# A change to a kernel

A Trainium2 kernel in raw Bass. Each change is traced through the code before it is run; then its result is given, and at the end why.

## The inputs

From the reference program:

~~~python
kernel_name = 'mk_recurrent_d1_jaxref_r4_863e00'
~~~

The reference program's inputs, by name, type and shape:

~~~text
L0_attn_src: float32 [4, 2048, 256]
L0_attn_Wq: float32 [256, 1024]
L0_attn_bq: float32 [1024]
L0_attn_Wk: float32 [256, 1024]
L0_attn_bk: float32 [1024]
L0_attn_Wv: float32 [256, 1024]
L0_attn_bv: float32 [1024]
L0_attn_Wo: float32 [1024, 256]
L0_attn_bo: float32 [256]
L0_attn_W1: float32 [256, 1024]
L0_attn_b1: float32 [1024]
L0_attn_W2: float32 [1024, 256]
L0_attn_b2: float32 [256]
L0_attn_g1: float32 [256]
L0_attn_be1: float32 [256]
L0_attn_g2: float32 [256]
L0_attn_be2: float32 [256]
L0_ffn_w_gate: float32 [704, 256]
L0_ffn_w_up: float32 [704, 256]
L0_ffn_w_down: float32 [256, 704]
~~~

## The kernel

This version passes the check below. Parts that the changes do not touch are left out, as marked.

~~~python
import numpy as np
import concourse.bass as bass
from concourse import mybir
from contextlib import ExitStack
F32 = mybir.dt.float32
F32R = mybir.dt.float32r
ALU = mybir.AluOpType
ACT = mybir.ActivationFunctionType
AX = mybir.AxisListType
NT = 64
NG = NT // 4
D = 256
NB = 4
# ... lines 14 to 18 left out
DEN_EPS = 1e-6
HALF = 352
# ... lines 21 to 24 left out
SIGNALS = (
    "A_xT", "A_k", "A_G", "A_bvwo", "A_wT", "A_ksm", "A_kv", "A_M",
    "A_wsh", "A_wTh", "A_xTh", "A_Kh", "A_xh", "A_e", "A_qc", "A_gt0", "A_mh",
# ... lines 28 to 40 stand in the diff
        self.e, self.seen = e, {}
    def wait_ge(self, sem, n):
        if n > self.seen.get(sem.name, 0):
            self.seen[sem.name] = n
            self.e.wait_ge(sem, n)
def f(ap):
    return ap.bitcast(F32)
def bcast(v, n):
    return v.unsqueeze(0).broadcast_to([128, n])
def mm3(e, outp, lh, ll, rh, rl, start, stop, check=False):
    e.matmul(outp, lh, rh, start=start, stop=False, skip_group_check=check)
    e.matmul(outp, lh, rl, start=False, stop=False, skip_group_check=check)
    return e.matmul(outp, ll, rh, start=False, stop=stop, skip_group_check=check)
def gate_up_rows():
    rows = []
    for s in range(4):
        lo, r = (s // 2) * HALF, 0
        while r < HALF:
            at = s * HALF + r
# ... lines 60 to 63 left out
def build(nc, src, Wq, bq, Wk, bk, Wv, bv, Wo, bo, W1, b1, W2, b2, g1, be1, g2, be2,
# ... lines 65 to 68 left out
    ks_dram = nc.dram_tensor("ks_scratch", [NB, 128, 256], F32, kind="Internal").ap()
    ctx = ExitStack()
    with ctx:
        S = {n: ctx.enter_context(nc.semaphore("s_" + n)) for n in SIGNALS}
        def pb(name, cols):
            return ctx.enter_context(nc.psum_tensor(name, [128, cols], F32))
        QH, AC, GU = pb("QH", 1024), pb("AC", 1024), pb("GU", 1024)
        TT, DN = pb("TT", 512), pb("DN", 512)
        def sb(name, shape, dt=F32, scope=ctx):
            return scope.enter_context(nc.sbuf_tensor(name, shape, dt))
        wqh, wql = sb("wqh", [128, 2, 1024], F32R), sb("wql", [128, 2, 1024], F32R)
        w1h, w1l = sb("w1h", [128, 2, 1024], F32R), sb("w1l", [128, 2, 1024], F32R)
        w2h, w2l = sb("w2h", [128, 8, D], F32R), sb("w2l", [128, 8, D], F32R)
# ... lines 82 to 88 stand in the diff
        nhalf = sb("nhalf", [128, 4])
        mv = sb("mv", [128, NT, 2])
        rstd = sb("rstd", [128, NT])
        A = ExitStack()
        wkh, wkl = sb("wkh", [128, 2, 1024], F32R, A), sb("wkl", [128, 2, 1024], F32R, A)
        bk1 = sb("bk1", [128, 1024], F32, A)
        Ex = sb("ex", [128, 1024], F32, A)
        wv_s, wo_s = sb("wv_s", [128, 2, 1024], F32, A), sb("wo_s", [128, 8, D], F32, A)
        bvwo = sb("bvwo", [128, 8, D], F32, A)
        bvc = sb("bvc", [128, 8], F32, A)
# ... lines 99 to 107 left out
        X = [sb(f"xa{i}", [128, 4, D], F32, A) for i in range(2)]
        U = [sb(f"u{i}", [128, 1024], F32, A) for i in range(2)]
        kacc = sb("kacc", [128, 1024], F32, A)
        Kh, Kl = sb("kh", [128, 1024], F32R, A), sb("kl", [128, 1024], F32R, A)
        xth = [sb(f"xth{i}", [128, 2, D], F32R, A) for i in range(2)]
        xtl = [sb(f"xtl{i}", [128, 2, D], F32R, A) for i in range(2)]
        xnh = [sb(f"xnh{i}", [128, D], F32R, A) for i in range(2)]
        xnl = [sb(f"xnl{i}", [128, D], F32R, A) for i in range(2)]
        bst = sb("bst", [128, 4, 6], F32, A)
# ... lines 117 to 123 stand in the diff
        Xb = [sb(f"xb{i}", [128, 4, D]) for i in range(2)]
        XN = sb("XN", [128, 4, D])
# ... lines 126 to 140 stand in the diff
        bs, mvb = sb("bs", [128, 4, 6]), sb("mvb", [128, 4, 2])
        vt, rsb = sb("vt", [128, 4]), sb("rsb", [128, 4])
        xTh, xTl = sb("xTh", [128, 2, 512], F32R), sb("xTl", [128, 2, 512], F32R)
        RH = [sb(f"rh{i}", [128, 512], F32R) for i in range(4)]
        RL = [sb(f"rl{i}", [128, 512], F32R) for i in range(4)]
        hqh, hql = sb("hqh", [128, 6, 128], F32R), sb("hql", [128, 6, 128], F32R)
# ... lines 147 to 186 left out
        def end_of_a(w):
# ... lines 188 to 194 left out
            w.wait_ge(S["A_ks"], 5 * NB)
            w.wait_ge(S["A_gt0"], NB)
            w.wait_ge(S["A_gt1"], NB)
            w.wait_ge(S["A_xl"], NT)
# ... lines 199 to 204 stand in the diff
            return XN[:, 2 * pr:2 * pr + 2, :].rearrange("p t d -> p (t d)")
# ... lines 206 to 211 left out
        def gu_bank(i, hf):
            return QH if (i % 4, hf) in GQ_PLACE else GU
# ... lines 214 to 217 left out
        def hh_done(i, hf):
            return 8 * (i // 4) + HU_ORDER.index((i % 4, hf)) + 1
        block = ctx.enter_context(nc.Block())
        @block.sync
        def _(e):
# ... lines 223 to 235 left out
            e.dma_start(bqc[:], bq.rearrange("(j p) -> p j", p=128), allow_slow_non_contiguous=True).then_inc(S["vec"], 16)
            e.dma_start(b1c[:], b1.rearrange("(j p) -> p j", p=128), allow_slow_non_contiguous=True).then_inc(S["vec"], 16)
# ... lines 238 to 243 left out
            for i in range(NT + 2):
# ... lines 245 to 251 stand in the diff
                    w.wait_ge(S["A_ml"], 4 * b + r + 1)
# ... lines 253 to 287 left out
                e.dma_start(Xb[g % 2][:], src_t[g]).then_inc(S[f"x{g % 2}"], 16)
# ... lines 289 to 318 stand in the diff
                    store(g - 1)
# ... lines 320 to 325 left out
        def _(e):
            w = Waits(e)
            def turn_x(pr):
# ... lines 329 to 345 left out
                for kt in range(2):
                    for t in range(2):
                        last = e.transpose(TT[:, kt * 256 + t * 128:kt * 256 + (t + 1) * 128],
                                           X[g % 2][:, t0 + t, kt * 128:(kt + 1) * 128], ident[:])
                last.then_inc(S["A_xT"], 1)
            def k_tile(i):
# ... lines 352 to 357 left out
                for half in range(2):
                    c = half * 512
                    w.wait_ge(S["A_u"], 2 * (i - 1) + half + 1)
                    for kt in range(2):
                        last = mm3(e, QH[:, c:c + 512], h[:, kt, o:o + 128], l[:, kt, o:o + 128],
                                   wkh[:, kt, c:c + 512], wkl[:, kt, c:c + 512], kt == 0, kt == 1)
                    last.then_inc(S["A_k"], 1)
            def g_tile(i):
# ... lines 366 to 372 left out
                for half in range(2):
# ... lines 374 to 376 left out
                    for kt, bank in ((0, AC), (1, GU)):
                        last = mm3(e, bank[:, c:c + 512], xnh[i % 2][:, kt * 128:(kt + 1) * 128],
# ... lines 379 to 381 left out
            def bv_wo(r):
# ... lines 383 to 385 left out
                for j in (2 * r, 2 * r + 1):
                    last = e.matmul(DN[:, (j % 2) * D:(j % 2 + 1) * D], kvt[:, j, :], wo_s[:, j, :], start=True, stop=True)
                last.then_inc(S["A_bvwo"], 1)
            def turn_w(n):
# ... lines 390 to 396 left out
                for i, t in enumerate(tiles):
                    last = e.transpose(DN[0:rows, i * 128:(i + 1) * 128], t, ident[:])
                last.then_inc(S["A_wT"], 1)
            def k_sums(b):
# ... lines 401 to 409 left out
                for j in range(8):
                    last = e.matmul(DN[:, 2 * j:2 * j + 2], kacc[:, j * 128:(j + 1) * 128], ones[:], start=True, stop=True)
                last.then_inc(S["A_ksm"], 1)
            def kv_map(b):
# ... lines 414 to 417 left out
                for hf, bank in ((0, TT), (1, DN)):
# ... lines 419 to 421 left out
                    for j in range(4 * hf, 4 * hf + 4):
                        for kt in range(2):
                            last = e.matmul(bank[:, (j % 4) * 128:(j % 4 + 1) * 128], wv_s[:, kt, j * 128:(j + 1) * 128],
                                            gt[:, kt, j * 128:(j + 1) * 128], start=(kt == 0), stop=(kt == 1))
                    last.then_inc(S["A_kv"], 1)
            def m_map(b, r):
                bank = (TT, DN)[r % 2]
# ... lines 429 to 434 left out
                for j in (2 * r, 2 * r + 1):
                    last = e.matmul(bank[:, (j % 2) * D:(j % 2 + 1) * D], kvt[:, j, :], wo_s[:, j, :], start=True, stop=True)
# ... lines 437 to 459 left out
            def turn_xn(g, pr):
# ... lines 461 to 468 left out
                for kt in range(2):
                    for t in range(2):
                        last = e.transpose(turn_dst(o, kt, t), turn_src(XN, pr, kt, t), ident[:])
                last.then_inc(S["xnT"], 1)
            def turn_xq(g, pr):
                w.wait_ge(S["xqp"], 2 * (2 * g + pr) + 2)
                w.wait_ge(S["guG"], 6 * g + (2 if pr else 0) + (1 if pr else 0))
                w.wait_ge(S["guQ"], 2 * g + (1 if pr else 0))
                if pr == 0:
                    w.wait_ge(S["hTh0"], 4 * g - 1)
                    w.wait_ge(S["hTl0"], 4 * g - 1)
                    w.wait_ge(S["x1Th"], 2 * g)
                    w.wait_ge(S["x1Tl"], 2 * g)
                else:
                    w.wait_ge(S["xnTh"], 2 * g + 2)
                    w.wait_ge(S["xnTl"], 2 * g + 2)
                    w.wait_ge(S["hTh0"], 4 * g)
                    w.wait_ge(S["hTl0"], 4 * g)
                x = xa[:].rearrange("p (t d) -> p t d", t=2)
                for kt in range(2):
                    for t in range(2):
                        last = e.transpose(turn_dst(TT, kt, t), turn_src(x, 0, kt, t), ident[:])
                last.then_inc(S["xqT"], 1)
            def proj(j, wh, wl):
                for kt in range(2):
                    last = mm3(e, QH[:, (j % 2) * 512:(j % 2 + 1) * 512], wh[:, kt, j * 128:(j + 1) * 128],
                               wl[:, kt, j * 128:(j + 1) * 128], xTh[:, kt, :], xTl[:, kt, :], kt == 0, kt == 1)
                return last
            def q_proj(g, j):
                w.wait_ge(S["xnTh"], 2 * g + 2)
                w.wait_ge(S["xnTl"], 2 * g + 2)
                w.wait_ge(S["A_wsh"], 2)
                w.wait_ge(S["A_wsl"], WSL[1])
                if j >= 2:
                    w.wait_ge(S["Q"], 8 * g + j - 1)
# ... lines 504 to 532 stand in the diff
                               RL[j % 4][:, t * 128:(t + 1) * 128], wh[:, j, :], wl[:, j, :],
                               j == 0 and t % 2 == 0, j == 7, True)
                return last
            def at_step(g, j):
                w.wait_ge(S["zh"], 8 * g + j + 1)
                w.wait_ge(S["zl"], 8 * g + j + 1)
                w.wait_ge(S["mld"], 48 * (g // 4 + 1))
                w.wait_ge(S["dc"], g + 1)
                acc(j, Mh, Ml).then_inc(S["at"], 1)
            def f_step(g, j):
                w.wait_ge(S["geh"], 8 * g + j + 1)
                w.wait_ge(S["gelv" if j % 2 else "gelp"], 4 * g + j // 2 + 1)
# ... lines 545 to 547 left out
                acc(j, w2h, w2l).then_inc(S["f"], 1)
# ... lines 549 to 557 stand in the diff
                for kt in range(2):
                    for t in range(2):
                        last = e.transpose(turn_dst(o, kt, t), turn_src(x1[g % 2], pr, kt, t), ident[:])
                last.then_inc(S["x1T"], 1)
            def h_proj(g, j):
                w.wait_ge(S["x1Th"], 2 * g + 2)
# ... lines 564 to 572 stand in the diff
                o, bank = (t % 2) * 128, gu_bank(i, hf)
                w.wait_ge(S["xqTh"], 2 * g + t // 2 + 1)
                w.wait_ge(S["xqTl"], 2 * g + t // 2 + 1)
                w.wait_ge(S["A_wTh"], 6)
                w.wait_ge(S["A_wTl"], 6)
                if (t, hf) == (1, 1):
                    w.wait_ge(S["Q"], 8 * g + 8)
                elif (t, hf) == (2, 1):
                    w.wait_ge(S["hh"], hh_done(4 * g + 1, 1))
                elif (t, hf) == (0, 1):
                    w.wait_ge(S["hh"], hh_done(4 * g - 1, 1) if g else 0)
# ... lines 584 to 586 left out
                for part in range(2):
                    c = hf * 704 + part * HALF
                    for kt in range(2):
                        last = mm3(e, bank[:, part * 512:part * 512 + HALF], xqh[:, kt, o:o + 128], xql[:, kt, o:o + 128],
                                   wgh[:, kt, c:c + HALF], wgl[:, kt, c:c + HALF], kt == 0, kt == 1)
                last.then_inc(gu_done(i, hf)[0], 1)
            def turn_h(i, hf):
                o = (TT, DN)[hf]
                g, t = i // 4, i % 4
                w.wait_ge(S["hqp"], 2 * i + 2)
                w.wait_ge(S["hb0"], 3)
                w.wait_ge(S["dw"], i)
                if hf == 0:
                    if t == 0:
# ... lines 601 to 607 stand in the diff
                    else:
                        w.wait_ge(S["x1Th"], 2 * g + 2)
                        w.wait_ge(S["x1Tl"], 2 * g + 2)
                        if g + 1 < NG:
                            w.wait_ge(S["xnTh"], 2 * g + 4)
                            w.wait_ge(S["xnTl"], 2 * g + 4)
# ... lines 614 to 620 stand in the diff
                last.then_inc(S["hT1" if hf else "hT0"], 1)
            def down(i):
                g, t = i // 4, i % 4
                w.wait_ge(S["hTh0"], i + 1)
                w.wait_ge(S["hTl0"], i + 1)
                w.wait_ge(S["hTh1"], i + 1)
                w.wait_ge(S["hTl1"], i + 1)
# ... lines 628 to 634 stand in the diff
                               wdh[0:rows, k, :], wdl[0:rows, k, :], k == 0, k == 5)
                last.then_inc(S["dw"], 1)
            turn_xq(0, 0)
            turn_xn(0, 0)
            turn_xn(0, 1)
            for g in range(NG):
# ... lines 641 to 648 left out
                    f_step(g - 1, 7)
# ... lines 650 to 682 stand in the diff
                turn_h(b, 0)
# ... lines 684 to 710 left out
        def _(e):
# ... lines 712 to 791 left out
                    split_w(split_at[i])
# ... lines 793 to 798 stand in the diff
                if j >= 2:
                    w.wait_ge(S["Q"], 8 * g + j - 1)
# ... lines 801 to 823 stand in the diff
                if j >= 2:
# ... lines 825 to 831 stand in the diff
                if j >= 4:
                    w.wait_ge(S["f"], 8 * g + j - 3)
                else:
                    w.wait_ge(S["at"], 8 * g + j + 5)
                ring_hi(j, EG[j % 2][:], "geh")
            def h_hi(i, hf):
                o = (TT, DN)[hf]
                w.wait_ge(S["hT1" if hf else "hT0"], i + 1)
                w.wait_ge(S["dw"], i)
                e.activation(hqh[:, 3 * hf:3 * hf + 3, :], o[:, 0:384].rearrange("p (k n) -> p k n", n=128),
                             ACT.Copy).then_inc(S["hTh1" if hf else "hTh0"], 1)
# ... lines 843 to 857 left out
            def x_abs(g, pr):
# ... lines 859 to 861 left out
                w.wait_ge(S["hqv"], 6 * (4 * g - 1 if pr == 0 else 4 * g))
                e.activation(HC[:, 0:512], xa[:], ACT.Abs, scale=GRID_MUL).then_inc(S["xqc"], 1)
            def xq_hi(g, pr):
                n = 2 * g + pr
                w.wait_ge(S["xqT"], n + 1)
                e.activation(xqh[:], pair(TT[:]), ACT.Copy).then_inc(S["xqTh"], 1)
            def xn_hi(g, pr):
                w.wait_ge(S["xnT"], 2 * g + pr + 1)
                e.activation(xTh[:, :, pr * 256:(pr + 1) * 256], pair((QH[:, 0:512], TT[:])[pr]), ACT.Copy).then_inc(S["xnTh"], 1)
            def x1_hi(g, pr):
# ... lines 872 to 881 stand in the diff
            xn_hi(0, 1)
            x_abs(0, 1)
            for g in range(NG):
                a, b, c, d = 4 * g, 4 * g + 1, 4 * g + 2, 4 * g + 3
                q_exp(g, 0)
# ... lines 887 to 918 stand in the diff
                z_hi(g, 1)
# ... lines 920 to 960 left out
        def _(e):
# ... lines 962 to 1052 left out
            def wT_lo(n):
# ... lines 1054 to 1056 left out
                e.tensor_tensor(lo, DN[0:rows, 0:len(tiles) * 128], f(hi), ALU.subtract).then_inc(S["A_wTl"], 1)
            def bvwo_out(r):
                w.wait_ge(S["A_bvwo"], r + 1)
                e.tensor_copy(bvwo[:, 2 * r:2 * r + 2, :], DN[:].rearrange("p (n d) -> p n d", n=2)).then_inc(S["A_bvc"], 1)
            def k_sums(b):
                w.wait_ge(S["A_ksm"], b + 1)
                if b:
                    w.wait_ge(S["A_Mc"], 8 * b)
                    w.wait_ge(S["A_ks"], 5 * b)
                e.tensor_copy(ksum[:], DN[:, 0:16].rearrange("p (j c) -> p j c", c=2)[:, :, 0]).then_inc(S["A_ks"], 1)
# ... lines 1067 to 1078 stand in the diff
                if b:
                    w.wait_ge(S["A_kv"], 2 * b)
# ... lines 1081 to 1084 left out
            def kv_out(b):
                w.wait_ge(S["A_bvm"], 4)
                w.wait_ge(S["A_M"], 4 * b)
                for hf, bank in ((0, TT), (1, DN)):
# ... lines 1089 to 1092 left out
            def m_out(b, r):
                bank, k = (TT, DN)[r % 2], 4 * b + r
# ... lines 1095 to 1099 left out
                w.wait_ge(S["A_ks"], 5 * b + 1)
                for j in (2 * r, 2 * r + 1):
                    e.scalar_tensor_tensor(m32[:, j % 2, :], bvwo[:, j, :], ksum[:, j:j + 1],
                                           bank[:, (j % 2) * D:(j % 2 + 1) * D], ALU.mult, ALU.add).then_inc(S["A_Mc"], 1)
                mo = m_buf(b, r)
                w.wait_ge(S["A_Mc"], 2 * k + 2)
                w.wait_ge(S["A_mh"], k + 1)
# ... lines 1107 to 1117 stand in the diff
            for i in range(NT + 2):
                if i in t_at:
                    quant_round(t_at[i])
                for n, at in ((1, 0), (2, 2), (3, 4)):
                    m = W_LATER[n][3] // 2
                    if i == at + 1:
                        split_w(n, 0, m, 2 * m)
                    if i == at + 2:
# ... lines 1126 to 1152 left out
                if i == 5:
# ... lines 1154 to 1156 left out
                    for p in (0, 64):
                        e.tensor_copy(kvt[p:p + 64, :, p:p + 64],
                                      bvc[p:p + 64, :].unsqueeze(2).broadcast_to([64, 8, 64])).then_inc(S["A_bvm"], 1)
# ... lines 1160 to 1162 left out
            for r in range(4):
# ... lines 1164 to 1178 stand in the diff
                w.wait_ge(S["hTh1" if hf else "hTh0"], i + 1)
                w.wait_ge(S["dw"], i)
                e.tensor_tensor(hql[:, 3 * hf:3 * hf + 3, :], o[:, 0:384].rearrange("p (k n) -> p k n", n=128),
                                f(hqh[:, 3 * hf:3 * hf + 3, :]), ALU.subtract).then_inc(S["hTl1" if hf else "hTl0"], 1)
            def gate_mul(i, hf):
                g, n = i // 4, hh_done(i, hf)
                bank, hb = gu_bank(i, hf), HB[i % 3][:, hf * HALF:(hf + 1) * HALF]
                w.wait_ge(S["th"], n)
                w.wait_ge(*gu_done(i, hf))
                e.scalar_tensor_tensor(hb, hb, 1.0, bank[:, 0:HALF], ALU.add, ALU.mult).then_inc(S["hu"], 1)
                w.wait_ge(S["hu"], n)
                e.tensor_tensor(hb, hb, bank[:, 512:512 + HALF], ALU.mult).then_inc(S["hh"], 1)
# ... lines 1191 to 1224 left out
                e.scalar_tensor_tensor(Gb[:, i % 4, :], Gb[:, i % 4, :], 1.0, DN[:, 0:D], ALU.add, ALU.mult).then_inc(S["gb"], 1)
            def xq_lo(g, pr):
                n = 2 * g + pr
                w.wait_ge(S["xqT"], n + 1)
                w.wait_ge(S["xqTh"], n + 1)
                e.tensor_tensor(xql[:], pair(TT[:]), f(xqh[:]), ALU.subtract).then_inc(S["xqTl"], 1)
# ... lines 1231 to 1254 left out
            def ln_stats(sem, g):
# ... lines 1256 to 1264 left out
                e.tensor_scalar(vt[:], mvb[:, :, 1], LN_EPS, None, ALU.add).then_inc(S[sem], 1)
            def ln_norm(sem, g, t):
                x = x1[g % 2]
                w.wait_ge(S[sem + "p"], 3 * g + 1)
                e.tensor_scalar(x[:, t, :], x[:, t, :], mvb[:, t, 0:1], rsb[:, t:t + 1], ALU.subtract, ALU.mult).then_inc(S[sem], 1)
            def ln_gain(sem, g, pr, gam):
                v = x1[g % 2][:, 2 * pr:2 * pr + 2, :]
                w.wait_ge(S[sem], 17 * g + 11 + 2 * pr + 2)
# ... lines 1273 to 1301 stand in the diff
                e.tensor_tensor(RL[j % 4][:], EG[j % 2][:], f(RH[j % 4][:]), ALU.subtract).then_inc(S["gelv"], 1)
# ... lines 1303 to 1308 stand in the diff
                x_norm(0, t)
# ... lines 1310 to 1312 left out
            xq_lo(0, 0)
            xT_half(0, 0, "xnT", "xnTh", "xnTl")
            xT_half(0, 1, "xnT", "xnTh", "xnTl")
            x_round(0, 1)
            for g in range(NG):
# ... lines 1318 to 1338 left out
                gate_mul(b, 0)
# ... lines 1340 to 1371 stand in the diff
                if g:
# ... lines 1373 to 1425 left out
        def _(e):
# ... lines 1427 to 1484 left out
            def x_plus_bo(g):
                w.wait_ge(S["xn"], 4 * g + 4)
# ... lines 1487 to 1506 stand in the diff
                e.tensor_tensor(hb, hb, spread(rs_h[:], 44), ALU.mult).then_inc(S["hqp"], 1)
            def h_out(i):
                hb = blocks(HB[i % 3][:, 0:704])
                w.wait_ge(S["hqv"], 6 * i + 6)
                e.tensor_tensor(hb, hb, spread(sn_h[:], 44), ALU.mult).then_inc(S["hqp"], 1)
            def x_in(g, pr):
                n = 2 * g + pr
                w.wait_ge(S["xqv"], 6 * n + 4)
                w.wait_ge(S["xqT"], n)
                e.tensor_tensor(blocks(xa[:]), blocks(x_quant(pr)), spread(rs_x[:], 32), ALU.mult).then_inc(S["xqp"], 1)
# ... lines 1517 to 1519 left out
                e.tensor_tensor(blocks(xa[:]), blocks(xa[:]), spread(sn_x[:], 32), ALU.mult).then_inc(S["xqp"], 1)
# ... lines 1521 to 1527 left out
            def x1_plus_b2(g):
                w.wait_ge(S["x1T"], 2 * g + 2)
                w.wait_ge(S["lnap"], 3 * g + 3)
                e.tensor_tensor(x1[g % 2][:], x1[g % 2][:], vec["b2"][:].unsqueeze(1).broadcast_to([128, 4, D]),
                                ALU.add).then_inc(S["xab"], 1)
            def final_mul(g):
                w.wait_ge(S["gb"], 4 * g + 4)
                w.wait_ge(S["lnbp"], 3 * g + 3)
                e.tensor_tensor(x1[g % 2][:], Gb[:], x1[g % 2][:], ALU.mult).then_inc(S["us"], 1)
# ... lines 1537 to 1539 left out
            x_in(0, 1)
# ... lines 1541 to 1567 stand in the diff
                ln_shift("lna", g, 0, "be1")
# ... lines 1569 to 1606 left out
~~~

## The check

Each version is built for the chip and then run in the instruction-level simulator with its race detector on. The run must end, and the outputs must be finite and agree with the reference within bounds. A version can fail by a data race, a semaphore race, a deadlock, NaN or inf, wrong values, a read of memory that it has not written, or a refusal by the build. The simulator fills memory that was never written with NaN and refuses most reads of bytes that still belong to an earlier tile.

## Change 1, to the kernel above

~~~diff
--- before.py
+++ after.py
@@ -28,13 +28,12 @@
     "cv", "A_b1", "A_wsl", "A_wTl", "A_xTl", "A_u", "A_K", "A_Kl1", "A_st", "A_xn", "A_qv", "A_bvm", "A_bvc",
     "A_ks", "A_gt1", "A_kvc", "A_Mc", "A_ml",
     "cp", "A_rs", "A_Kl0", "A_xl", "A_kacc", "A_qp",
-    "xnT", "xqT", "q", "guG", "guQ", "hT0", "hT1", "dw", "dn", "dt", "zt", "at", "f", "h", "x1T",
-    "qe", "qsh", "th", "hqc", "xqc", "xqTh", "xnTh", "hTh0", "hTh1", "dc", "zh", "gth", "x1Th", "ge", "geh",
-    "hb0", "qm", "Q", "hu", "hh", "hqv", "xqv", "xqTl", "xnTl", "hTl0", "hTl1", "zi", "ztc", "zqe", "zl", "gb",
+    "xnT", "xqT", "q", "guG", "guQ", "hT0", "hT1", "dw", "dn", "dt", "zt", "zs", "at", "f", "h", "x1T",
+    "qr", "qe", "th", "hqc", "xqc", "xqTh", "xnTh", "hTh0", "hTh1", "dc", "zc", "zh", "gth", "x1Th", "ge", "geh",
+    "hb0", "sel", "Q", "hu", "hh", "hqv", "xqv", "xqTl", "xnTl", "hTl0", "hTl1", "zi", "zq", "zl", "gb",
     "x1Tl", "gelv", "lna", "lnb", "xn", "fo",
-    "qsl", "hqp", "xqp", "zqo", "gelp", "lnap", "lnbp", "us", "xab", "xnb",
+    "hqp", "xqp", "gelp", "lnap", "lnbp", "us", "xab", "xnb",
     "wraw", "wgr", "wdr", "vec", "wv", "x0", "x1", "m0", "m1", "kst", "mld", "out0", "out1",
-    "zb0", "zb1", "zb2", "zb3",
 )
 class Waits:
     def __init__(self, e):
@@ -82,7 +81,7 @@
         wgh, wgl = sb("wgh", [128, 2, 1408], F32R), sb("wgl", [128, 2, 1408], F32R)
         wdh, wdl = sb("wdh", [128, 6, D], F32R), sb("wdl", [128, 6, D], F32R)
         vec = {n: sb("v_" + n, [128, D]) for n in ("bo", "g1", "be1", "b2", "g2", "be2")}
-        bqc, bq1, b1c = sb("bqc", [128, 8]), sb("bq1", [128, 8]), sb("b1c", [128, 8])
+        bqc, b1c = sb("bqc", [128, 8]), sb("b1c", [128, 8])
         ident = sb("ident", [128, 128])
         ones = sb("ones", [128, 2])
         neg1 = sb("neg1", [128, 1])
@@ -117,7 +116,7 @@
         vtm = sb("vtm", [128, 4], F32, A)
         am_w, sn_w, rs_w = (sb(n, [128, 88], F32, A) for n in ("am_w", "sn_w", "rs_w"))
         ksum = sb("ksum", [128, 8], F32, A)
-        ksA = sb("ksA", [128, 256], F32R, A)
+        ksA = sb("ksA", [128, 256], F32, A)
         kvt = sb("kvt", [128, 8, 128], F32, A)
         mh, ml = sb("mh", [128, 2 * D], F32R, A), sb("ml", [128, 2 * D], F32R, A)
         A.close()
@@ -126,15 +125,14 @@
         xa, HC = sb("xa", [128, 512]), sb("hc", [128, 704])
         am_x, sn_x, rs_x = (sb(n, [128, 32]) for n in ("am_x", "sn_x", "rs_x"))
         xqh, xql = sb("xqh", [128, 2, D], F32R), sb("xql", [128, 2, D], F32R)
-        ksB = sb("ksB", [128, 256], F32R)
+        ksB = sb("ksB", [128, 256])
         Mh, Ml = sb("Mh", [128, 8, D], F32R), sb("Ml", [128, 8, D], F32R)
         x1 = [sb(f"x1{i}", [128, 4, D]) for i in range(2)]
         Q32 = sb("Q32", [128, 8, 512])
         EG = [sb(f"eg{i}", [128, 512]) for i in range(2)]
-        ZB = [*(sb(f"zb{i}", [128, 512]) for i in range(2)), *EG]
-        dn_s = sb("dn_s", [32, 512])
-        zt = dn_s[0:16, :]
-        d1, den, zi = sb("d1", [128, 4, 32]), sb("den", [128, 4, 16]), sb("zi", [128, 4, 16])
+        dn_s = sb("dn_s", [128, 512])
+        zs, sel = sb("zs", [32, 512], F32R), sb("sel", [32, 8, 128], F32R)
+        den, zi, zhl = sb("den", [128, 4, 16]), sb("zi", [128, 4, 16]), sb("zhl", [128, 4, 32], F32R)
         HB = [sb(f"hb{i}", [128, 736]) for i in range(3)]
         Gb = sb("Gb", [128, 4, D])
         am_h, sn_h, rs_h = (sb(n, [128, 44]) for n in ("am_h", "sn_h", "rs_h"))
@@ -199,6 +197,8 @@
             w.wait_ge(S["kst"], 16 * NB)
             w.wait_ge(S["m0"], 32 * 2 * NB)
             w.wait_ge(S["m1"], 32 * 2 * NB)
+        def head_row(j):
+            return 4 * (j % 4) + 2 * (j // 4)
         def bx_done(g):
             return S[f"x{g % 2}"], 16 * (8 + g // 2 + 1)
         def x_quant(pr):
@@ -245,7 +245,7 @@
                 if i and i % TB == 0:
                     b = i // TB - 1
                     w.wait_ge(S["A_ks"], 5 * b + 5)
-                    e.dma_start(ks_dram[b], f(ksA[:])).then_inc(S["kst"], 16)
+                    e.dma_start(ks_dram[b], ksA[:]).then_inc(S["kst"], 16)
                 if 3 <= i % TB <= 6 and i > TB:
                     b, r = i // TB - 1, i % TB - 3
                     w.wait_ge(S["A_mh"], 4 * b + r + 1)
@@ -289,30 +289,15 @@
             def load_m(b):
                 if b:
                     w.wait_ge(S["at"], 8 * 4 * b)
-                    w.wait_ge(S["dn"], 8 * 4 * b)
+                    w.wait_ge(S["dn"], 4 * b)
                 e.dma_start(f(Mh[:].rearrange("p j d -> p (j d)")), m_dram[b, 0]).then_inc(S["mld"], 16)
                 e.dma_start(f(Ml[:].rearrange("p j d -> p (j d)")), m_dram[b, 1]).then_inc(S["mld"], 16)
-                e.dma_start(f(ksB[:]), ks_dram[b]).then_inc(S["mld"], 16)
-            def z_load(g, j):
-                w.wait_ge(S["ztc"], g + 1)
-                if j >= 4:
-                    if j % 2:
-                        w.wait_ge(S["zqo"], 4 * g + (j - 4) // 2 + 1)
-                    else:
-                        w.wait_ge(S["zqe"], 4 * g + (j - 4) // 2 + 1)
-                elif j >= 2:
-                    w.wait_ge(S["Q"], 8 * g + j + 5)
-                else:
-                    w.wait_ge(S["zqo" if j % 2 else "zqe"], 4 * (g - 1) + (j + 4) // 2 + 1)
-                e.dma_start(ZB[j % 4][:], zt[2 * j:2 * j + 2, :].unsqueeze(1).broadcast_to([2, 64, 512])).then_inc(
-                    S[f"zb{j % 4}"], 16)
+                e.dma_start(ksB[:], ks_dram[b]).then_inc(S["mld"], 16)
             def store(g):
                 w.wait_ge(S["fo"], g + 1)
                 e.dma_start(out_t[g], x1[g % 2][:]).then_inc(S[f"out{g % 2}"], 16)
             load_m(0)
             for g in range(NG):
-                for j in range(8):
-                    z_load(g, j)
                 if g + 1 < NG:
                     load_xb(g + 1)
                 if g:
@@ -504,29 +489,40 @@
                 else:
                     w.wait_ge(S["ge"], 8 * (g - 1) + 7 + j)
                 proj(j, wqh, wql).then_inc(S["q"], 1)
-            def den_step(g, j):
-                w.wait_ge(S["qsh"], 8 * g + j + 1)
-                w.wait_ge(S["qsl"], 8 * g + j + 1)
+            def den_sums(g):
+                w.wait_ge(S["Q"], 8 * g + 8)
                 w.wait_ge(S["mld"], 48 * (g // 4 + 1))
                 if g:
                     w.wait_ge(S["lnb"], 17 * (g - 1) + 1)
-                ks = ksB[:, j * 32:(j + 1) * 32]
-                e.matmul(AC[0:32, 0:512], ks, RH[j % 4][:], start=(j == 0), stop=False)
-                e.matmul(AC[0:32, 0:512], ks, RL[j % 4][:], start=False, stop=(j == 7)).then_inc(S["dn"], 1)
+                for half in range(2):
+                    for c in range(4):
+                        j = 4 * half + c
+                        last = e.matmul(AC[c * 32:(c + 1) * 32, 0:512], ksB[:, j * 32:(j + 1) * 32], Q32[:, j, :],
+                                        start=half == 0, stop=half == 1, skip_group_check=True, tile_position=(0, c * 32))
+                last.then_inc(S["dn"], 1)
             def den_turn(g):
                 w.wait_ge(S["dc"], g + 1)
                 w.wait_ge(S["hTh1"], 4 * g + 1)
                 w.wait_ge(S["hTl1"], 4 * g + 1)
                 for t in range(4):
-                    last = e.transpose(DN[:, t * 32:(t + 1) * 32], dn_s[:, t * 128:(t + 1) * 128], ident[0:32, 0:32])
+                    last = e.transpose(DN[:, t * 128:(t + 1) * 128], dn_s[:, t * 128:(t + 1) * 128], ident[:])
                 last.then_inc(S["dt"], 1)
             def z_turn(g):
-                w.wait_ge(S["zi"], 3 * g + 3)
+                w.wait_ge(S["zi"], 4 * g + 4)
                 w.wait_ge(S["hTh0"], 4 * g + 1)
                 w.wait_ge(S["hTl0"], 4 * g + 1)
                 for t in range(4):
-                    last = e.transpose(TT[0:16, t * 128:(t + 1) * 128], zi[:, t, :], ident[:])
+                    last = e.transpose(TT[0:32, t * 128:(t + 1) * 128], f(zhl[:, t, :]), ident[:])
                 last.then_inc(S["zt"], 1)
+            def z_spread(g, j):
+                w.wait_ge(S["zc"], g + 1)
+                w.wait_ge(S["sel"], 8)
+                if j >= 2:
+                    w.wait_ge(S["zh"], 8 * g + j - 1)
+                    w.wait_ge(S["zl"], 8 * g + j - 1)
+                else:
+                    w.wait_ge(S["hh"], hh_done(4 * g + 2, 1))
+                e.matmul(QH[:, (j % 2) * 512:(j % 2 + 1) * 512], sel[:, j, :], zs[:], start=True, stop=True).then_inc(S["zs"], 1)
             def acc(j, wh, wl):
                 for t in range(4):
                     last = mm3(e, AC[:, t * D:(t + 1) * D], RH[j % 4][:, t * 128:(t + 1) * 128],
@@ -549,9 +545,9 @@
             def turn_x1(g, pr):
                 o = (QH[:, 0:512], TT[:])[pr]
                 w.wait_ge(S["lnap"], 3 * g + 2 + pr)
-                w.wait_ge(S["q"], 8 * g + 8)
                 if pr == 0:
-                    w.wait_ge(S["hh"], hh_done(4 * g + 2, 1))
+                    w.wait_ge(S["zh"], 8 * g + 8)
+                    w.wait_ge(S["zl"], 8 * g + 8)
                 else:
                     w.wait_ge(S["hTh0"], 4 * g + 3)
                     w.wait_ge(S["hTl0"], 4 * g + 3)
@@ -564,9 +560,11 @@
                 w.wait_ge(S["x1Tl"], 2 * g + 2)
                 w.wait_ge(S["A_wsh"], 3)
                 w.wait_ge(S["A_wsl"], WSL[2])
-                w.wait_ge(S["hh"], hh_done(4 * g + 2, 1))
                 if j >= 2:
                     w.wait_ge(S["ge"], 8 * g + j - 1)
+                else:
+                    w.wait_ge(S["zh"], 8 * g + 8)
+                    w.wait_ge(S["zl"], 8 * g + 8)
                 proj(j, w1h, w1l).then_inc(S["h"], 1)
             def gate_up(i, hf):
                 g, t = i // 4, i % 4
@@ -601,7 +599,7 @@
                         w.wait_ge(S["xqTh"], 2 * g + 2)
                         w.wait_ge(S["xqTl"], 2 * g + 2)
                     elif t == 1:
-                        w.wait_ge(S["ztc"], g + 1)
+                        w.wait_ge(S["zc"], g + 1)
                     elif t == 2:
                         w.wait_ge(S["hTh0"], i)
                         w.wait_ge(S["hTl0"], i)
@@ -614,7 +612,7 @@
                 else:
                     w.wait_ge(S["gb"], i)
                     if t == 1:
-                        w.wait_ge(S["zi"], 3 * g + 1)
+                        w.wait_ge(S["zi"], 4 * g + 1)
                 for k in range(3):
                     c = hf * HALF + k * 128
                     last = e.transpose(o[:, k * 128:(k + 1) * 128], HB[i % 3][:, c:c + 128], ident[:])
@@ -628,7 +626,7 @@
                 w.wait_ge(S["A_wTh"], 12)
                 w.wait_ge(S["A_wTl"], 12)
                 if t == 0:
-                    w.wait_ge(S["zi"], 3 * g + 1)
+                    w.wait_ge(S["zi"], 4 * g + 1)
                 for k in range(6):
                     rows = 96 if k % 3 == 2 else 128
                     last = mm3(e, DN[:, 0:D], hqh[0:rows, k, :], hql[0:rows, k, :],
@@ -650,33 +648,29 @@
                 q_proj(g, 2)
                 gate_up(a, 0)
                 q_proj(g, 3)
-                den_step(g, 0)
                 q_proj(g, 4)
                 if g:
                     down(a - 1)
                 q_proj(g, 5)
                 q_proj(g, 6)
-                den_step(g, 1)
-                den_step(g, 2)
                 q_proj(g, 7)
                 gate_up(b, 0)
-                den_step(g, 3)
+                turn_xq(g, 1)
+                den_sums(g)
                 gate_up(b, 1)
-                den_step(g, 4)
-                turn_xq(g, 1)
-                den_step(g, 5)
                 turn_h(a, 1)
-                den_step(g, 6)
-                den_step(g, 7)
                 turn_h(a, 0)
                 den_turn(g)
                 gate_up(c, 1)
                 z_turn(g)
                 gate_up(d, 0)
                 down(a)
+                z_spread(g, 0)
+                z_spread(g, 1)
                 gate_up(c, 0)
                 for j in range(6):
                     at_step(g, j)
+                    z_spread(g, j + 2)
                 turn_h(b, 1)
                 at_step(g, 6)
                 at_step(g, 7)
@@ -793,6 +787,8 @@
             for r in range(4):
                 m_hi(NB - 1, r)
             end_of_a(w)
+            def q_bank(j):
+                return QH[:, (j % 2) * 512:(j % 2 + 1) * 512]
             def q_exp(g, j):
                 w.wait_ge(S["q"], 8 * g + j + 1)
                 w.wait_ge(S["vec"], 160)
@@ -801,23 +797,18 @@
                 else:
                     w.wait_ge(S["geh"], 8 * (g - 1) + 7 + j)
                     w.wait_ge(S["gelv" if j % 2 else "gelp"], 4 * (g - 1) + 4)
-                e.activation(EG[j % 2][:], QH[:, (j % 2) * 512:(j % 2 + 1) * 512], ACT.Exp, bias=bqc[:, j:j + 1]).then_inc(S["qe"], 1)
+                e.activation(EG[j % 2][:], q_bank(j), ACT.Relu, bias=bqc[:, j:j + 1]).then_inc(S["qr"], 1)
+                w.wait_ge(S["qr"], 8 * g + j + 1)
+                e.activation(q_bank(j), q_bank(j), ACT.Exp, bias=bqc[:, j:j + 1]).then_inc(S["qe"], 1)
             def ring_hi(j, src, sem):
                 e.activation(RH[j % 4][:], src, ACT.Copy).then_inc(S[sem], 1)
-            def q_hi(g, j):
-                w.wait_ge(S["Q"], 8 * g + j + 1)
-                if j >= 4:
-                    w.wait_ge(S["dn"], 8 * g + j - 3)
-                else:
-                    w.wait_ge(S["f"], 8 * (g - 1) + j + 5)
-                ring_hi(j, Q32[:, j, :], "qsh")
             def z_hi(g, j):
-                w.wait_ge(S["zqo" if j % 2 else "zqe"], 4 * g + j // 2 + 1)
+                w.wait_ge(S["zq"], 8 * g + j + 1)
                 if j >= 4:
                     w.wait_ge(S["at"], 8 * g + j - 3)
                 else:
-                    w.wait_ge(S["dn"], 8 * g + j + 5)
-                ring_hi(j, Q32[:, j, :], "zh")
+                    w.wait_ge(S["f"], 8 * (g - 1) + j + 5)
+                ring_hi(j, q_bank(j), "zh")
             def gelu(g, j):
                 w.wait_ge(S["h"], 8 * g + j + 1)
                 w.wait_ge(S["vec"], 160)
@@ -825,7 +816,7 @@
                     w.wait_ge(S["geh"], 8 * g + j - 1)
                     w.wait_ge(S["gelv" if j % 2 else "gelp"], 4 * g + j // 2)
                 else:
-                    w.wait_ge(S["zqo" if j % 2 else "zqe"], 4 * g + 4)
+                    w.wait_ge(S["Q"], 8 * g + 7 + j)
                 e.activation(EG[j % 2][:], QH[:, (j % 2) * 512:(j % 2 + 1) * 512], ACT.Gelu, bias=b1c[:, j:j + 1]).then_inc(S["ge"], 1)
             def gelu_hi(g, j):
                 w.wait_ge(S["ge"], 8 * g + j + 1)
@@ -872,10 +863,13 @@
                 w.wait_ge(S["x1T"], 2 * g + pr + 1)
                 e.activation(xTh[:, :, pr * 256:(pr + 1) * 256], pair((QH[:, 0:512], TT[:])[pr]), ACT.Copy).then_inc(S["x1Th"], 1)
             def den_copy(g):
-                w.wait_ge(S["dn"], 8 * g + 8)
-                for k in range(4):
-                    w.wait_ge(S[f"zb{k}"], 32 * g)
-                e.activation(dn_s[:], AC[0:32, 0:512], ACT.Copy).then_inc(S["dc"], 1)
+                w.wait_ge(S["dn"], g + 1)
+                w.wait_ge(S["dt"], g)
+                e.activation(dn_s[:], AC[:, 0:512], ACT.Copy).then_inc(S["dc"], 1)
+            def z_copy(g):
+                w.wait_ge(S["zt"], g + 1)
+                w.wait_ge(S["zs"], 8 * g)
+                e.activation(zs[:], TT[0:32, :], ACT.Copy).then_inc(S["zc"], 1)
             x_abs(0, 0)
             xq_hi(0, 0)
             xn_hi(0, 0)
@@ -887,32 +881,25 @@
                 if g:
                     h_hi(a - 1, 0)
                 q_exp(g, 1)
-                q_hi(g, 0)
                 gate_tanh(a, 1)
-                q_hi(g, 1)
                 q_exp(g, 2)
                 gate_tanh(a, 0)
-                q_hi(g, 2)
                 q_exp(g, 3)
                 q_exp(g, 4)
-                q_hi(g, 3)
                 if g:
                     g_tanh(a - 1)
-                q_hi(g, 4)
                 q_exp(g, 5)
                 h_abs(a)
                 q_exp(g, 6)
-                q_hi(g, 5)
                 q_exp(g, 7)
-                q_hi(g, 6)
                 gate_tanh(b, 0)
-                q_hi(g, 7)
+                xq_hi(g, 1)
+                den_copy(g)
                 gate_tanh(b, 1)
-                xq_hi(g, 1)
                 h_hi(a, 1)
-                den_copy(g)
                 h_hi(a, 0)
                 gate_tanh(c, 1)
+                z_copy(g)
                 h_abs(b)
                 gate_tanh(d, 0)
                 z_hi(g, 0)
@@ -1067,12 +1054,10 @@
                 w.wait_ge(S["A_ks"], 5 * b + 1)
                 w.wait_ge(S["cv"], 3)
                 w.wait_ge(S["kst"], 16 * b)
-                for n, p in ((1, 0), (3, 64)):
-                    c0 = p // 64
-                    e.tensor_copy(ksA[p:p + 64, c0::34], ksum[p:p + 64, :]).then_inc(S["A_ks"], 1)
-                    w.wait_ge(S["A_ks"], 5 * b + n + 1)
-                    e.tensor_tensor(ksA[p:p + 64, c0 + 16::34], ksum[p:p + 64, :], f(ksA[p:p + 64, c0::34]),
-                                    ALU.subtract).then_inc(S["A_ks"], 1)
+                for p in (0, 64):
+                    for half in range(2):
+                        c0 = 128 * half + 2 * half + p // 64
+                        e.tensor_copy(ksA[p:p + 64, c0:c0 + 97:32], ksum[p:p + 64, 4 * half:4 * half + 4]).then_inc(S["A_ks"], 1)
             def g_out(b):
                 w.wait_ge(S["A_G"], 2 * TB * (b + 1))
                 w.wait_ge(S["A_qv"], 40 if b else 30)
@@ -1107,11 +1092,10 @@
                 e.tensor_tensor(mo[1], m32[:].rearrange("p n d -> p (n d)"), f(mo[0]), ALU.subtract).then_inc(S["A_ml"], 1)
             e.memset(ones[:], 1.0).then_inc(S["cv"], 1)
             e.memset(neg1[:], -1.0).then_inc(S["cv"], 1)
-            e.memset(f(ksA[:]), 0.0).then_inc(S["cv"], 1)
+            e.memset(ksA[:], 0.0).then_inc(S["cv"], 1)
             split_w(0, 0, 2, 2)
             w.wait_ge(S["vec"], 160)
             e.tensor_scalar(bk1[:], bk1[:], 1.0, None, ALU.add).then_inc(S["A_b1"], 1)
-            e.tensor_scalar(bq1[:], bqc[:], 1.0, None, ALU.add).then_inc(S["A_b1"], 1)
             ln_group(0)
             ln_apply(0)
             xT_lo(0)
@@ -1164,15 +1148,11 @@
                 m_out(NB - 1, r)
             end_of_a(w)
             def q_elu(g, j):
-                bank, eb = QH[:, (j % 2) * 512:(j % 2 + 1) * 512], EG[j % 2]
+                bank, r = QH[:, (j % 2) * 512:(j % 2 + 1) * 512], EG[j % 2]
+                w.wait_ge(S["qr"], 8 * g + j + 1)
                 w.wait_ge(S["qe"], 8 * g + j + 1)
-                e.tensor_scalar(eb[:], eb[:], 1.0, None, ALU.min).then_inc(S["qm"], 1)
-                w.wait_ge(S["qm"], 8 * g + j + 1)
-                w.wait_ge(S["q"], 8 * g + j + 1)
-                w.wait_ge(S["A_b1"], 2)
-                w.wait_ge(S["zh"], 8 * (g - 1) + j + 1)
-                w.wait_ge(S["zl"], 8 * (g - 1) + j + 1)
-                e.scalar_tensor_tensor(Q32[:, j, :], bank, bq1[:, j:j + 1], eb[:], ALU.add, ALU.max).then_inc(S["Q"], 1)
+                w.wait_ge(S["zq"], 8 * (g - 1) + j + 1)
+                e.scalar_tensor_tensor(Q32[:, j, :], bank, 1.0, r[:], ALU.min, ALU.add).then_inc(S["Q"], 1)
             def h_lo(i, hf):
                 o = (TT, DN)[hf]
                 w.wait_ge(S["hT1" if hf else "hT0"], i + 1)
@@ -1273,29 +1253,29 @@
                 e.tensor_tensor(v, v, vec[gam][:].unsqueeze(1).broadcast_to([128, 2, D]), ALU.mult).then_inc(S[sem], 1)
             def den_inverse(g):
                 w.wait_ge(S["dt"], g + 1)
-                e.tensor_copy(d1[:], DN[:, 0:128].rearrange("p (t c) -> p t c", t=4)).then_inc(S["zi"], 1)
-                w.wait_ge(S["zi"], 3 * g + 1)
-                e.scalar_tensor_tensor(den[:], d1[:, :, 0:16], DEN_EPS, d1[:, :, 16:32], ALU.add, ALU.add).then_inc(S["zi"], 1)
-                w.wait_ge(S["zi"], 3 * g + 2)
+                e.tensor_scalar(den[:].rearrange("p t (c k) -> p t c k", c=4),
+                                DN[:].rearrange("p (t c k) -> p t c k", t=4, c=4)[:, :, :, 0:4],
+                                DEN_EPS, None, ALU.add).then_inc(S["zi"], 1)
+                w.wait_ge(S["zi"], 4 * g + 1)
+                e.reciprocal(zi[:], den[:]).then_inc(S["zi"], 1)
+                w.wait_ge(S["zi"], 4 * g + 2)
                 w.wait_ge(S["zt"], g)
-                e.reciprocal(zi[:], den[:]).then_inc(S["zi"], 1)
-            def z_out(g):
-                w.wait_ge(S["zt"], g + 1)
-                w.wait_ge(S["dt"], g + 1)
-                e.tensor_copy(zt, TT[0:16, :]).then_inc(S["ztc"], 1)
+                e.tensor_copy(zhl[:, :, 0:16], zi[:]).then_inc(S["zi"], 1)
+                w.wait_ge(S["zi"], 4 * g + 3)
+                e.tensor_tensor(zhl[:, :, 16:32], zi[:], f(zhl[:, :, 0:16]), ALU.subtract).then_inc(S["zi"], 1)
             def z_mul(g, j):
-                w.wait_ge(S[f"zb{j % 4}"], 16 * (2 * g + j // 4 + 1))
-                w.wait_ge(S["qsh"], 8 * g + j + 1)
-                w.wait_ge(S["qsl"], 8 * g + j + 1)
-                e.tensor_tensor(Q32[:, j, :], Q32[:, j, :], ZB[j % 4][:], ALU.mult).then_inc(S["zqe"], 1)
+                bank = QH[:, (j % 2) * 512:(j % 2 + 1) * 512]
+                w.wait_ge(S["zs"], 8 * g + j + 1)
+                w.wait_ge(S["dn"], g + 1)
+                e.tensor_tensor(bank, Q32[:, j, :], bank, ALU.mult).then_inc(S["zq"], 1)
             def z_lo(g, j):
-                w.wait_ge(S["zqo" if j % 2 else "zqe"], 4 * g + j // 2 + 1)
+                w.wait_ge(S["zq"], 8 * g + j + 1)
                 w.wait_ge(S["zh"], 8 * g + j + 1)
                 if j >= 4:
                     w.wait_ge(S["at"], 8 * g + j - 3)
                 else:
-                    w.wait_ge(S["dn"], 8 * g + j + 5)
-                e.tensor_tensor(RL[j % 4][:], Q32[:, j, :], f(RH[j % 4][:]), ALU.subtract).then_inc(S["zl"], 1)
+                    w.wait_ge(S["f"], 8 * (g - 1) + j + 5)
+                e.tensor_tensor(RL[j % 4][:], QH[:, (j % 2) * 512:(j % 2 + 1) * 512], f(RH[j % 4][:]), ALU.subtract).then_inc(S["zl"], 1)
             def gelu_lo(g, j):
                 w.wait_ge(S["geh"], 8 * g + j + 1)
                 w.wait_ge(S["f"] if j >= 4 else S["at"], 8 * g + j - 3 if j >= 4 else 8 * g + j + 5)
@@ -1303,6 +1283,11 @@
             def final_add(g):
                 w.wait_ge(S["us"], g + 1)
                 e.scalar_tensor_tensor(x1[g % 2][:], x1[g % 2][:], 0.5, Xb[g % 2][:], ALU.mult, ALU.add).then_inc(S["fo"], 1)
+            for j in range(8):
+                c = head_row(j)
+                w.wait_ge(S["cp"], 2)
+                e.tensor_tensor(sel[:, j, :].rearrange("p (s n) -> p s n", s=2), ident[0:32, c:c + 2].unsqueeze(2).broadcast_to([32, 2, 64]),
+                                ident[0:32, 16 + c:18 + c].unsqueeze(2).broadcast_to([32, 2, 64]), ALU.add).then_inc(S["sel"], 1)
             for i in range(3):
                 e.memset(HB[i][:, 704:736], 0.0).then_inc(S["hb0"], 1)
             for t in range(4):
@@ -1340,32 +1325,27 @@
                 if g:
                     for t in range(4):
                         ln_norm("lnb", g - 1, t)
+                xq_lo(g, 1)
                 gate_mul(b, 1)
-                xq_lo(g, 1)
                 h_lo(a, 1)
                 h_scale(b)
                 h_lo(a, 0)
                 den_inverse(g)
                 if g:
                     ln_gain("lnb", g - 1, 0, "g2")
-                z_out(g)
-                if g:
                     ln_gain("lnb", g - 1, 1, "g2")
                 gate_mul(c, 1)
                 h_round(b)
                 gate_mul(d, 0)
                 z_mul(g, 0)
+                z_mul(g, 1)
                 z_lo(g, 0)
-                z_mul(g, 2)
                 z_lo(g, 1)
                 gate_mul(c, 0)
-                z_lo(g, 2)
-                z_lo(g, 3)
-                z_mul(g, 4)
-                z_mul(g, 6)
-                z_lo(g, 4)
-                z_lo(g, 5)
-                z_lo(g, 6)
+                for j in range(2, 7):
+                    z_mul(g, j)
+                    z_lo(g, j)
+                z_mul(g, 7)
                 h_scale(c)
                 g_mul(a)
                 z_lo(g, 7)
@@ -1487,20 +1467,10 @@
                 if g >= 2:
                     w.wait_ge(S[f"out{g % 2}"], 16 * (g // 2))
                 e.tensor_tensor(x1[g % 2][:], XN[:], vec["bo"][:].unsqueeze(1).broadcast_to([128, 4, D]), ALU.add).then_inc(S["xnb"], 1)
-            def q_lo(g, j):
-                w.wait_ge(S["qsh"], 8 * g + j + 1)
-                w.wait_ge(S["Q"], 8 * g + j + 1)
-                w.wait_ge(S["dn"] if j >= 4 else S["f"], 8 * g + j - 3 if j >= 4 else 8 * (g - 1) + j + 5)
-                e.tensor_tensor(RL[j % 4][:], Q32[:, j, :], f(RH[j % 4][:]), ALU.subtract).then_inc(S["qsl"], 1)
             def gelu_lo(g, j):
                 w.wait_ge(S["geh"], 8 * g + j + 1)
                 w.wait_ge(S["f"] if j >= 4 else S["at"], 8 * g + j - 3 if j >= 4 else 8 * g + j + 5)
                 e.tensor_tensor(RL[j % 4][:], EG[j % 2][:], f(RH[j % 4][:]), ALU.subtract).then_inc(S["gelp"], 1)
-            def z_mul(g, j):
-                w.wait_ge(S[f"zb{j % 4}"], 16 * (2 * g + j // 4 + 1))
-                w.wait_ge(S["qsh"], 8 * g + j + 1)
-                w.wait_ge(S["qsl"], 8 * g + j + 1)
-                e.tensor_tensor(Q32[:, j, :], Q32[:, j, :], ZB[j % 4][:], ALU.mult).then_inc(S["zqo"], 1)
             def h_in(i):
                 hb = blocks(HB[i % 3][:, 0:704])
                 w.wait_ge(S["hqv"], 6 * i + 4)
@@ -1541,27 +1511,17 @@
             x_out(0, 1)
             for g in range(NG):
                 a, b, c, d = 4 * g, 4 * g + 1, 4 * g + 2, 4 * g + 3
-                for j in range(4):
-                    q_lo(g, j)
                 h_in(a)
-                q_lo(g, 4)
                 if g:
                     ln_rstd("lnb", g - 1)
-                q_lo(g, 5)
                 h_out(a)
-                q_lo(g, 6)
-                q_lo(g, 7)
                 h_in(b)
                 if g:
                     ln_shift("lnb", g - 1, 0, "be2")
                     ln_shift("lnb", g - 1, 1, "be2")
-                z_mul(g, 1)
-                z_mul(g, 3)
                 h_out(b)
-                z_mul(g, 5)
                 if g:
                     final_mul(g - 1)
-                z_mul(g, 7)
                 h_in(c)
                 ln_rstd("lna", g)
                 h_out(c)
~~~

### Trace

1. The hunks, in the diff's order.
 - SIGNALS: drops `qsh`, `qsl`, `qm`, `ztc`, `zqe`, `zqo`, `zb0..3`; adds `zs`, `qr`, `zc`, `sel`, `zq`.
 - Buffers: `bq1`, `d1`, `ZB` go. `ksA`/`ksB` become F32, `dn_s` is [128,512], and `zs`, `sel`, `zhl` are new.
 - `head_row` is new. The `ks_dram` copy loses its bitcasts.
 - Sync: `z_load` goes; `load_m` waits `dn` at 4b.
 - PE: `den_step` becomes `den_sums` (AC, four column tiles); `den_turn` fills DN; `z_turn` writes TT[0:32]; `z_spread` writes QH. Waits change in `turn_x1`, `h_proj`, `turn_h`, `down`. The loop order changes and `turn_xq(g, 1)` moves.
 - ACT: Relu to EG, Exp in place in QH, `z_hi` from QH, new `z_copy`, reordered loop.
 - DVE: new `ksA` columns, `q_elu`, `den_inverse`, `z_mul`, `z_lo`, `sel` setup, reordered loop.
 - GpSimd: `q_lo` and `z_mul` go.

2. `ksA` columns. For half 0, `c0` is 0 or 1 and `c0:c0+97:32` gives 0, 32, 64, 96. For half 1, c0 is 130 or 131, giving 130, 162, 194, 226. Slice j therefore has its sums in column 2*half + p//64, and the memset zeros the rest. Increments per b are one for `ksum` plus four, so the DMA's `5 * b + 5` matches.

3. `den_sums`. Tile c writes AC[32c:32c+32] with `start=half == 0`. Does one start wipe another tile's sum? The Trainium skill's PSUM page says first_mm clears a bank × the quadrants written, and each c owns one quadrant, so half 1 accumulates properly. Both operands are F32, with K=128 and M=32, and the output's start partition equals the column position. Partitions 4 to 31 of each quadrant are zero, not unwritten.

4. Head order. Row 4c + 2*half + s after `[:, :, :, 0:4]` equals `head_row(j) + s` with c=j%4 and half=j//4. `sel` adds ident columns c+s and 16+c+s, which picks the hi and lo rows of `zs`. For j=5, head_row is 4+2=6, and den column 1*4+2*1=6. The values agree.

5. `den_inverse` has four increments. The first reads DN, and `turn_h(b,1)` and `down(a)` wait `4 * g + 1`. `zhl` is overwritten only after `zt` ≥ g. `z_turn` waits 4g+4. `z_copy` waits `zt` g+1 and `zs` 8g, and `turn_h(b,0)` waits `zc`. These orders close.

6. ELU. Relu(x) + min(exp x, 1) gives x+1 or exp x. Exp waits `qr` before overwriting the bank that Relu read, and DVE waits `qe`. EG reuse for j ≥ 2 is held by `Q` at 8g+j-1, and gelu's first two by 8g+7 and 8g+8. The result is right and ordered.

7. `z_spread` on QH. Spreads 0 and 1 wait `hh_done(4 * g + 2, 1)`, which frees QH from tile (c,1). Spread 2 waits `zh`/`zl` 8g+1 and spread 7 waits 8g+6. `z_mul(7)` sits before `g_mul(a)`, which `turn_h(b, 1)` needs through `gb`; spread 7 is issued before that turn, so no cycle appears there. `turn_x1` pr 0 waits `zh`/`zl` 8g+8.

8. Q32 reuse. `z_mul` waits `dn` g+1, so the sums have read it, and `q_elu` of the next group waits `zq`. It is closed by `w.wait_ge(S["zq"], 8 * (g - 1) + j + 1)`.

9. The move of `turn_xq(g, 1)`. New PE order: `gate_up(b, 0)`, `turn_xq(g, 1)`, `den_sums(g)`, `gate_up(b, 1)`. The function is untouched: `w.wait_ge(S["guG"], 6 * g + (2 if pr else 0) + (1 if pr else 0))` and `w.wait_ge(S["guQ"], 2 * g + (1 if pr else 0))`. For g=0, pr=1 it needs `guG` ≥ 3 and `guQ` ≥ 1. Who raises them? Only `last.then_inc(gu_done(i, hf)[0], 1)` in `gate_up`, one increment per call. Has the call that gives the `guQ` increment been issued by then?

10. Counting. Up to that place in group 0 the calls are those for (a,1), (a,0) and (b,0): three increments over the two semaphores together, with (a,1) in the omitted start of the loop. The waits need 3 + 1 = 4. The banks say the same: `gate_up` (1,1) waits `Q` 8g+8, the release of QH, and (2,1) waits `hh_done(4 * g + 1, 1)`, so (b,1) and (c,1) are the two QH calls per group. Group 0's first `guQ` increment comes from `gate_up(b, 1)`.

11. Could another call supply it? The body of `gu_done` is omitted, but however it divides the increments, three calls cannot meet a total of four. In a middle group, g=8, the needs are 51 and 17, total 68; the 64 earlier calls plus three give 67. The last group, g=15, needs 124 against 123. In the kernel before, `turn_xq` stood after `gate_up(b, 1)`, giving exactly four.

12. Consequence. PE stops at `wait_ge` on `guQ` in group 0, and `gate_up(b, 1)` is behind it on the same queue. `xqT` never reaches 2, so ACT stays in `xq_hi(0, 1)` ahead of `den_copy`, and DVE in `xq_lo(0, 1)` ahead of `gate_mul(b, 1)`. No other engine raises `guQ`. The wait also protected `xqh`, which `gate_up(b, 1)` still reads for t=1 at offset 128, so it reflects a real dependency.

13. Weighing. The sums, head order, reciprocal split and QH handoffs hold in the printed lines. The self-wait on PE is certain on every schedule and is met in the first group, before any output is stored. The forecast is a deadlock with PE waiting for `guQ` ≥ 1.

Verdict before the run: it deadlocks (chance of passing: 3 in 100).

### Result

The version was refused by the build.

~~~text
AssertionError: ran out of SBUF while allocating tensor hql (dt.float32r[128, 6, 128]); need 3072B, have 3008B (base=226336, top=229344)
  line 1564, in kernel: build(nc, *args, out)
  line 144, in build: hqh, hql = sb("hqh", [128, 6, 128], F32R), sb("hql", [128, 6, 128], F32R)
  line 77, in sb: return scope.enter_context(nc.sbuf_tensor(name, shape, dt))
~~~

## Trying a fix

The message says `hql` needs 3072 B per partition (6*128*4) and 3008 B remain below `top=229344`: 64 short. The buffer hunk set it off. It frees `bq1` (32), two `zb` buffers (4096) and `d1` (512), 4640 together, but adds `zs` (2048), `sel` (4096) and `zhl` (512), 6656: 2016 more. A repair needs at least 64 bytes, likely more if left-out lines allocate. `zs` can live in `dn_s[0:32, :]`, since `den_turn` precedes `z_copy`; this returns 2048, ending 32 below the old total. `z_copy` must then follow `dt` g+1, and `den_copy` the last group's spreads, `zs` 8g. Steps 9 to 12 also hold: `turn_xq(g, 1)` must follow `gate_up(b, 1)`, the source of its `guQ` count, so that line's move is undone.

~~~diff
--- before.py
+++ after.py
@@ -131,6 +131,6 @@
         Q32 = sb("Q32", [128, 8, 512])
         EG = [sb(f"eg{i}", [128, 512]) for i in range(2)]
-        dn_s = sb("dn_s", [128, 512])
-        zs, sel = sb("zs", [32, 512], F32R), sb("sel", [32, 8, 128], F32R)
+        dn_s = sb("dn_s", [128, 512], F32R)
+        zs, sel = dn_s[0:32, :], sb("sel", [32, 8, 128], F32R)
         den, zi, zhl = sb("den", [128, 4, 16]), sb("zi", [128, 4, 16]), sb("zhl", [128, 4, 32], F32R)
         HB = [sb(f"hb{i}", [128, 736]) for i in range(3)]
@@ -506,5 +506,5 @@
                 w.wait_ge(S["hTl1"], 4 * g + 1)
                 for t in range(4):
-                    last = e.transpose(DN[:, t * 128:(t + 1) * 128], dn_s[:, t * 128:(t + 1) * 128], ident[:])
+                    last = e.transpose(DN[:, t * 128:(t + 1) * 128], f(dn_s[:, t * 128:(t + 1) * 128]), ident[:])
                 last.then_inc(S["dt"], 1)
             def z_turn(g):
@@ -523,5 +523,5 @@
                 else:
                     w.wait_ge(S["hh"], hh_done(4 * g + 2, 1))
-                e.matmul(QH[:, (j % 2) * 512:(j % 2 + 1) * 512], sel[:, j, :], zs[:], start=True, stop=True).then_inc(S["zs"], 1)
+                e.matmul(QH[:, (j % 2) * 512:(j % 2 + 1) * 512], sel[:, j, :], zs, start=True, stop=True).then_inc(S["zs"], 1)
             def acc(j, wh, wl):
                 for t in range(4):
@@ -656,7 +656,7 @@
                 q_proj(g, 7)
                 gate_up(b, 0)
-                turn_xq(g, 1)
                 den_sums(g)
                 gate_up(b, 1)
+                turn_xq(g, 1)
                 turn_h(a, 1)
                 turn_h(a, 0)
@@ -866,9 +866,10 @@
                 w.wait_ge(S["dn"], g + 1)
                 w.wait_ge(S["dt"], g)
-                e.activation(dn_s[:], AC[:, 0:512], ACT.Copy).then_inc(S["dc"], 1)
+                w.wait_ge(S["zs"], 8 * g)
+                e.activation(f(dn_s[:]), AC[:, 0:512], ACT.Copy).then_inc(S["dc"], 1)
             def z_copy(g):
                 w.wait_ge(S["zt"], g + 1)
-                w.wait_ge(S["zs"], 8 * g)
-                e.activation(zs[:], TT[0:32, :], ACT.Copy).then_inc(S["zc"], 1)
+                w.wait_ge(S["dt"], g + 1)
+                e.activation(zs, TT[0:32, :], ACT.Copy).then_inc(S["zc"], 1)
             x_abs(0, 0)
             xq_hi(0, 0)
~~~

The shared buffer leaves 32 bytes more than the kernel before the change, so every allocation should fit. `dt` and `zs` order both reuses, and the denominators stay full F32 through `f`. Moving `turn_xq(g, 1)` back gives four gate increments for its total of four; ACT and DVE wait for it without holding anything it needs in printed lines. The risks are left-out ACT order around `z_hi`, and the first build of the column-tiled F32 sums. Chance of passing: 73 in 100.

The patched version was refused by the build.

~~~text
DOES NOT COMPILE: [INTERNAL_ERROR] [NCC_INLA001] Unhandled exception with message: === BIR verification failed ===
Reason: Instruction output is consumed by FP32r matmult I-3071 but is not rounded to FP32r
Instruction: I-13992
Opcode: Activation
Instruction Source: (Activation: I-13992)Source Kernel "kernel:"File "kernel.py",line 869
Output index: 0
Argument AP:
Access Pattern: [[512,128],[1,512]]
Offset: 0
Memory Location: {dn_s}@SB<0,175776>(128x2048)#Internal DebugInfo: <dn_s||[128, 512]>
[cut]
~~~

### A second try, on top of the first

The run shows that the first cause was right and allocation now passes, but the patch fell short. The printed part of the cut message names an Activation whose output, pattern `[[512,128],[1,512]]` at offset 0 of `dn_s`, is not rounded to FP32r although an FP32r matmult consumes it. That is `den_copy`, writing all 128 rows through `f`; `z_spread` reads rows 0 to 31 of the same tensor. The rule catches this buffer sharing although `z_copy` rewrites the rows. A repair must keep full F32 sums apart and still save 2048 bytes. `xTh` suits: its printed writers all output F32R, `q_proj` finishes with it at `q` 8g+8, and `x1_hi` writes it only after `turn_x1`, which waits `zh` 8g+8 and so follows every spread. `zs` becomes `xTh[0:32, 0, :]`; `dn_s` returns to F32.

~~~diff
--- before.py
+++ after.py
@@ -131,6 +131,6 @@
         Q32 = sb("Q32", [128, 8, 512])
         EG = [sb(f"eg{i}", [128, 512]) for i in range(2)]
-        dn_s = sb("dn_s", [128, 512], F32R)
-        zs, sel = dn_s[0:32, :], sb("sel", [32, 8, 128], F32R)
+        dn_s = sb("dn_s", [128, 512])
+        sel = sb("sel", [32, 8, 128], F32R)
         den, zi, zhl = sb("den", [128, 4, 16]), sb("zi", [128, 4, 16]), sb("zhl", [128, 4, 32], F32R)
         HB = [sb(f"hb{i}", [128, 736]) for i in range(3)]
@@ -140,4 +140,5 @@
         vt, rsb = sb("vt", [128, 4]), sb("rsb", [128, 4])
         xTh, xTl = sb("xTh", [128, 2, 512], F32R), sb("xTl", [128, 2, 512], F32R)
+        zs = xTh[0:32, 0, :]
         RH = [sb(f"rh{i}", [128, 512], F32R) for i in range(4)]
         RL = [sb(f"rl{i}", [128, 512], F32R) for i in range(4)]
@@ -506,5 +507,5 @@
                 w.wait_ge(S["hTl1"], 4 * g + 1)
                 for t in range(4):
-                    last = e.transpose(DN[:, t * 128:(t + 1) * 128], f(dn_s[:, t * 128:(t + 1) * 128]), ident[:])
+                    last = e.transpose(DN[:, t * 128:(t + 1) * 128], dn_s[:, t * 128:(t + 1) * 128], ident[:])
                 last.then_inc(S["dt"], 1)
             def z_turn(g):
@@ -866,9 +867,9 @@
                 w.wait_ge(S["dn"], g + 1)
                 w.wait_ge(S["dt"], g)
-                w.wait_ge(S["zs"], 8 * g)
-                e.activation(f(dn_s[:]), AC[:, 0:512], ACT.Copy).then_inc(S["dc"], 1)
+                e.activation(dn_s[:], AC[:, 0:512], ACT.Copy).then_inc(S["dc"], 1)
             def z_copy(g):
                 w.wait_ge(S["zt"], g + 1)
-                w.wait_ge(S["dt"], g + 1)
+                w.wait_ge(S["zs"], 8 * g)
+                w.wait_ge(S["q"], 8 * g + 8)
                 e.activation(zs, TT[0:32, :], ACT.Copy).then_inc(S["zc"], 1)
             x_abs(0, 0)
~~~

`z_copy` writes F32R into a tensor whose printed writers are F32R, and the space total is unchanged from the first patch. The waits on `q` and `x1T` bracket the borrowed rows, and both halves of `xTh` are rewritten before `h_proj` reads them. The risks are a further build rule behind the cut message and, in left-out lines, a wait cycle or a write to `xTh` between the projections. Chance of passing: 77 in 100.

The patched version passed the check.

The run confirms that the patched version fits, builds and agrees with the reference; it was not run on a chip. The patch cures the space fault. The `q` wait adds no order, since `q_exp` already made it. `zs` loses its own buffer and `turn_xq(g, 1)` its earlier place, a move not tested alone. "still save 2048 bytes" is too strong: 64 were missing at `hql`. That spreads precede both `turn_x1` calls rests partly on left-out lines.

## Why change 1 failed

The message reports that SBUF ran out at `hql`. A tensor's bytes are reserved on all 128 partitions, whatever its partition count, so the 32-partition `zs` and `sel` save nothing and `dn_s` costs the same in both shapes. The kernel before had about 1952 B left after `hql`. The second refusal shows that the build wants an Activation's output rounded to FP32r when it takes an FP32r matmult to consume that output; before, `dn_s` fed no such matmult. The rule does not reach every write: the DMAs in `load_m` fill `Mh` and `Ml` through `f`, the products in `acc` read both, and those versions build.

On a chip. The build refuses this version, so no program exists and nothing reaches a chip.

The trace in hindsight. The miss is in step 1: it names `zs`, `sel` and `zhl` as new and `bq1`, `d1` and `ZB` as gone, but no later step adds their bytes. The declarations printed up to and including `hql` come to 212748 B of plain data, 244 B under the 208 KiB that the Trainium skill's SBUF page leaves after the DMA scratch. That called for an exact sum including the rounding of small tensors. The plain total alone does not prove the refusal, but it shows that a change of this size could not be waved through.

Steps 9 to 12 name a second fault, which no run reached because the build stopped first. `turn_xq(g, 1)` needs counts that total four in group 0, while three `gate_up` calls precede it; the first of these is inferred from the order of the banks. The reasoning looks sound, and the patched version places the turn after `gate_up(b, 1)`, so it lacks that fault. Step 13 and the verdict were wrong to forecast the deadlock as the outcome, since allocation comes before any schedule.

To carry over. When a change swaps SBUF buffers in a kernel that nearly fills 208 KiB, add up the bytes per partition, counting a [32, N] tensor at its full row size, before tracing any semaphore.
